# Graph attention layer followed by slice attention over 6250 nodes

A Trainium2 kernel in raw Bass, and a series of changes to it. Each change is traced through the code, then its result is given.

The nodes lie in `X` as T = 50 tiles of R = 125 rows, and the edges are packed into items of Q * 128 slots, each belonging to one tile. In the edge loop SP loads an item's slots, GpSimd gathers rows of `node_table` into one of U = 3 slots of `Gt`, and VectorE fills `V[:, u]` with a one-hot row per edge scaled by its score. TensorE transposes `V`, ScalarE takes the sign into `own_T` and later the exponential of `z`, and VectorE rewrites `V` with the resulting weights so that TensorE can sum the edges of each node into a PSUM bank. VectorE keeps the running maximum and sum, and adds a finished tile to `X`; later blocks compute the slice softmax, the sums and the output. In the edge loop the orderings between engines, and between dependent instructions of one engine, come mostly from semaphores; most of their thresholds are written as functions of the item number `i`, some of the round `k`.

## The inputs

The reference program's inputs, by name, type and shape:

~~~text
x: float32 [6250, 256]
src: int32 [100000]
dst: int32 [100000]
L0_gnn_W_layer: float32 [256, 256]
L0_gnn_b_layer: float32 [256]
L0_gnn_w_a1: float32 [1, 256]
L0_gnn_b_a1: float32 [1]
L0_gnn_w_a2: float32 [1, 256]
L0_gnn_b_a2: float32 [1]
L0_mix_wq: float32 [256, 256]
L0_mix_bq: float32 [256]
L0_mix_wk: float32 [256, 256]
L0_mix_bk: float32 [256]
L0_mix_wv: float32 [256, 256]
L0_mix_bv: float32 [256]
L0_mix_wo: float32 [256, 256]
L0_mix_bo: float32 [256]
L0_ffn_W_fx: float32 [256, 512]
L0_ffn_b_fx: float32 [512]
L0_ffn_W_x: float32 [256, 512]
L0_ffn_b_x: float32 [512]
L0_ffn_W_slice: float32 [64, 64]
L0_ffn_b_slice: float32 [64]
L0_ffn_W_q: float32 [64, 64]
L0_ffn_W_k: float32 [64, 64]
L0_ffn_W_v: float32 [64, 64]
L0_ffn_W_out: float32 [512, 256]
L0_ffn_b_out: float32 [256]
L0_ffn_temperature: float32 [1, 8, 1, 1]
~~~

## The kernel

This version passes the check below. Parts that the changes do not touch are left out, as marked.

~~~python
from contextlib import ExitStack
import concourse.bass as bass
from concourse import mybir
F32 = mybir.dt.float32
I32 = mybir.dt.int32
BF16 = mybir.dt.bfloat16
U8 = mybir.dt.uint8
ALU = mybir.AluOpType
ACT = mybir.ActivationFunctionType
AX = mybir.AxisListType.X
N = 6250
D = 256
E = 100000
R = 125
T = N // R
DC = D // 128
EP = 125
EJ = E // EP
TW = D + 2
Q = 17
CH = Q * 128
ITEMS = T + E // CH + 1
U = 3
TAIL = T % U or U
ITEMS += (TAIL - ITEMS) % U
MIN_ROUNDS, MAX_ROUNDS = (T - TAIL) // U, (ITEMS - TAIL) // U
NOBODY = 200
CHUNKS = (0, 80, 240, 480, EJ)
CW = max(hi - lo for lo, hi in zip(CHUNKS, CHUNKS[1:]))
H = 5
TA = 26
SB = 40
HEADS = 8
HD = D // HEADS
FH = 8
G = 64
INNER = FH * G
IC = INNER // 128
EPS = 1e-5
LN_EPS = 1e-5
NORM_EPS = 1e-6
SLICE_SCALE = G ** -0.5
class Arena:
    def __init__(self, tensor, start, end):
        self.tensor, self.at, self.end = tensor, start, end
    def take(self, partitions, *shape, dtype=F32):
        n = 1
        for s in shape:
            n *= s
        words = n if dtype in (F32, I32) else (n + 1) // 2 if dtype == BF16 else (n + 3) // 4
        assert self.at + words <= self.end, (self.at, words, self.end)
        ap = self.tensor[0:partitions, self.at:self.at + words]
        self.at += words
        if dtype != F32:
            ap = ap.bitcast(dtype)
        if len(shape) == 2:
            ap = ap.rearrange("p (a b) -> p a b", a=shape[0])
        if len(shape) == 3:
            ap = ap.rearrange("p (a b c) -> p a b c", a=shape[0], b=shape[1])
        return ap
def bass_gps(nc, x, src, dst, gnn_W, gnn_b, gnn_wa1, gnn_ba1, gnn_wa2, gnn_ba2,
# ... lines 62 to 64 left out
    with ctx:
        def sem(name):
            return ctx.enter_context(nc.semaphore(name))
        def row(v):
            return v.rearrange("(a d) -> a d", a=1)
        bank = [ctx.enter_context(nc.psum_tensor(f"bank{i}", [128, 512], F32)) for i in range(8)]
        X = ctx.enter_context(nc.sbuf_tensor("X", [R, T, D], F32))
        BIG_W = T * INNER
        REST_W = 14400
        big = ctx.enter_context(nc.sbuf_tensor("big", [128, BIG_W], F32))
        rest = ctx.enter_context(nc.sbuf_tensor("rest", [128, REST_W], F32))
        table = nc.dram_tensor("node_table", [N, TW], F32, kind="Internal").ap()
        slots = nc.dram_tensor("edge_slots", [(ITEMS) * CH, 2], I32, kind="Internal").ap()
# ... lines 78 to 86 left out
        WT = keep.take(128, DC, D)
# ... lines 88 to 90 left out
        with ExitStack() as _:
# ... lines 92 to 143 left out
            QT = b.take(128, DC, N)
            wq, wk, wv, wo = (b.take(128, DC, D) for _ in range(4))
            W = b.take(128, DC, D)
# ... lines 147 to 156 left out
            M = b.take(128, DC, D)
            B = b.take(128, DC, 128)
# ... lines 159 to 169 left out
            with nc.Block() as block:
                @block.sync
                def _(sp):
# ... lines 173 to 179 left out
                    for lo, hi in ((0, 112), (112, R)):
                        sp.dma_start(X[lo:hi], xv[lo:hi]).then_inc(x_in, 16)
                    def chunked(w):
                        return w.rearrange("(c p) n -> p c n", p=128)
                    def column(v):
                        return v.rearrange("(c p) -> p c", p=128)
# ... lines 186 to 239 left out
                def _(pe):
# ... lines 241 to 278 left out
                    def turn(t, u):
                        pe.wait_ge(xn_done, t + 1)
                        for c in range(DC):
                            mm = pe.transpose(bank[0][:, c * R:(c + 1) * R], xn[:, u, c * 128:(c + 1) * 128],
                                              ident[0:R, 0:R])
                        mm.then_inc(xnT_psum, 1)
                    def project(t, u, ahead):
                        pe.wait_ge(xnT_done, t + 1)
                        pe.wait_ge(av_done, 2 * t)
# ... lines 288 to 341 left out
                    def norms(t, u):
                        for c in range(DC):
                            mm = pe.matmul(bank[3 * u][:, c * R:(c + 1) * R], B[:, c, :], QT[:, c, bass.ds(t * R, R)],
                                           start=True, stop=True)
                        mm.then_inc(norm_psum, 1)
                    def mix(t):
                        pe.wait_ge(mixed, t)
                        pe.wait_ge(qn_done, t + 1)
                        for c in range(DC):
                            pe.matmul(bank[1][0:R, 0:D], qn[:, c, :], M[:, c, :], start=c == 0, stop=False)
                        pe.matmul(bank[1][0:R, 0:D], ones[0:1, 0:R], bo, start=False, stop=True).then_inc(mix_psum, 1)
                    norms(0, 0)
                    with pe.Fori(0, T // 2 - 1) as k:
# ... lines 355 to 368 left out
                def _(act):
# ... lines 370 to 378 left out
                    for c, (lo, hi) in enumerate(zip(CHUNKS[:-1], CHUNKS[1:-1])):
                        with act.Fori(0, T // H) as k:
                            for h in range(H):
                                t = H * k + h
                                act.wait_ge(scanned_s, c * T + t + 1)
                                act.copy(first[:, bass.ds(t, 1)], scanned[:, h, hi - lo - 1:hi - lo]).then_inc(carried, 1)
                    act.wait_ge(stats_done, 1)
                    act.activation(rstd, var, ACT.Sqrt).then_inc(std_done, 1)
                    def turned(t, u):
                        act.wait_ge(xnT_psum, t + 1)
                        act.copy(xnT[:, u].rearrange("p c r -> p (c r)"), bank[0][:, 0:DC * R]).then_inc(xnT_done, 1)
                    def k_and_q(t, u, ahead):
                        if ahead:
                            act.wait_ge(q_psum, t)
# ... lines 393 to 409 left out
                def _(dve):
                    n = [0]
                    def step(ins):
                        n[0] += 1
                        ins.then_inc(rk, 1)
                        dve.wait_ge(rk, n[0])
# ... lines 416 to 425 left out
                    dve.memset(signs[:, 0:1], float(EJ)).then_inc(to_count, 1)
                    dve.tensor_scalar(below, iota_r[0:EP, 0:TA], -1.0, -0.5, ALU.mult, ALU.add).then_inc(to_count, 1)
                    with dve.Fori(0, (T - TA) // 2) as k:
                        for half in range(2):
# ... lines 430 to 437 left out
                    dve.wait_ge(prefixed, 1)
                    step(dve.tensor_copy(first, bank[0][0:EP, 0:T]))
                    step(dve.tensor_copy(total, bank[1][0:EP, 0:T]))
                    step(dve.tensor_scalar(chunks_i, total, 1.0 / CH, 0.5 - 0.5 / CH, ALU.mult, ALU.add))
# ... lines 442 to 445 left out
                    step(dve.tensor_scalar(total, total, float(CH), -1.0, ALU.mult, ALU.add))
                    step(dve.tensor_tensor(first, first, total, ALU.add))
                    dve.memset(pick, 0.0).then_inc(added, H)
                    for c, (lo, hi) in enumerate(zip(CHUNKS, CHUNKS[1:])):
                        w = hi - lo
                        tiles = tile_f[:, lo:hi]
                        if c:
                            dve.wait_ge(carried, c * T)
                        with dve.Fori(0, T // H) as k:
                            g = c * T + H * k
                            dve.wait_ge(picked, g)
                            for h in range(H):
                                dve.tensor_scalar(masks[:, h, 0:w], tiles, iota_r[0:EP, bass.ds(H * k + h, 1)], None,
                                                  ALU.is_equal).then_inc(masked, 1)
                            if hi < EJ:
                                dve.wait_ge(carried, g)
                            for h in range(H):
                                dve.wait_ge(masked, g + (h + 1))
                                dve.tensor_tensor_scan(scanned[:, h, 0:w], one_row[:, 0:w], masks[:, h, 0:w],
                                                       first[:, bass.ds(H * k + h, 1)], ALU.mult,
                                                       ALU.add).then_inc(scanned_s, 1)
                            for h in range(H):
# ... lines 468 to 471 left out
                        dve.wait_ge(chunk_psum, c + 1)
                        dve.tensor_copy(place[:, lo:hi], bank[4 + c % 2][0:EP, 0:w]
                                        ).then_inc(place_ready, w // (2 * SB))
                    step(dve.tensor_tensor(cmp, begun.unsqueeze(1).to_broadcast([EP, ITEMS, T]),
                                           iota2[0:EP].unsqueeze(2).to_broadcast([EP, ITEMS, T]), ALU.is_le))
                    step(dve.tensor_reduce(item_row, cmp, AX, ALU.add))
                    dve.memset(is_same[:, 0:1], 0.0).then_inc(flags, 1)
                    dve.memset(is_last[:, 0:1], 0.0).then_inc(flags, 1)
                    dve.memset(item_tile[:, 0:1], 0).then_inc(flags, 1)
                    dve.tensor_tensor(is_same[:, 1:ITEMS], item_row[:, 1:ITEMS], item_row[:, 0:ITEMS - 1],
                                      ALU.is_equal).then_inc(flags, 1)
                    dve.tensor_tensor(is_last[:, 1:ITEMS], item_row[:, 0:ITEMS - 1], item_row[:, 1:ITEMS],
                                      ALU.is_lt).then_inc(flags, 1)
# ... lines 485 to 518 left out
                    def normalise(t, u):
                        dve.tensor_scalar(xn[:, u, 0:D], X[:, t, :], rstd[:, bass.ds(t, 1)], shift[:, bass.ds(t, 1)],
                                          ALU.mult, ALU.add).then_inc(xn_done, 1)
# ... lines 522 to 540 left out
                    with dve.Fori(0, T // 2 - 1) as k:
                        for u in range(2):
                            t = 2 * k + u
                            dve.wait_ge(table_out[1 - u], 16 * k + (16 if u else 0))
                            dve.wait_ge(kx_psum, t)
                            normalise(t + 1, 1 - u)
# ... lines 547 to 568 left out
                    def inverses(t, u):
                        dve.wait_ge(norm_psum, t + 1)
                        dve.wait_ge(qn_done, t)
                        dve.tensor_scalar(qr.rearrange("p c r -> p (c r)"), bank[3 * u][:, 0:DC * R], NORM_EPS, None,
                                          ALU.add).then_inc(norm_eps, 1)
                        dve.wait_ge(norm_eps, t + 1)
                        dve.reciprocal(qr, qr).then_inc(norm_inv, 1)
                    def divide(t):
                        dve.wait_ge(norm_inv, t + 1)
                        dve.tensor_tensor(qn, QT[:, :, bass.ds(t * R, R)], qr, ALU.mult).then_inc(qn_done, 1)
                    def add(t):
                        dve.wait_ge(mix_psum, t + 1)
                        dve.tensor_tensor(X[:, t, :], X[:, t, :], bank[1][0:R, 0:D], ALU.add).then_inc(mixed, 1)
# ... lines 582 to 600 left out
        WL = a.take(128, DC, INNER)
        bL = a.take(R, INNER)
        after_stats = a.at
        with ExitStack() as _:
            b = Arena(big, 0, BIG_W)
            Gt = b.take(128, U, Q * TW)
            V = b.take(128, U, Q, R)
            own_T = b.take(R, Q * 128, dtype=BF16)
            item = a.take(128, U, Q * 2, dtype=I32)
            score, local = a.take(128, U, Q), a.take(128, U, Q)
            most = a.take(128, R)
            WxT, Wx = a.take(G, FH, D), a.take(128, DC, INNER)
            Wsl, bx, bsl, temp = a.take(G, G), a.take(G, FH), a.take(128, G), a.take(128, FH)
            fw_in, fw_psum, fw_done = sem("fw_in"), sem("fw_psum"), sem("fw_done")
            old, new, zn, zo, mo, fade, keepf = (a.take(R, 1) for _ in range(7))
            base = a.take(R, T)
            cm = a.take(R, 2)
            left = a.take(R, 2)
            parts = a.take(R, 3, 2, dtype=BF16)
            ident16 = a.take(128, 128, dtype=BF16)
            cm_e = a.take(128, Q, 2)
            z, weight = a.take(128, Q), a.take(128, Q)
            AGG = a.take(R, D + 1)
            An, AnT, flagT = a.take(R, D + 1), a.take(128, DC, R), a.take(1, R)
            sinv = a.take(R, 1)
            GROUPS = [range(g, min(g + 4, Q)) for g in range(0, Q, 4)]
            NG = len(GROUPS)
            PARTS = [range(8), range(8, Q)]
            assert NG == 5
            bT, bMost, bCM, bAgg, bAnT, bOut = (0, 1, 2), 3, 4, 5, 7, 6
            item_in, half_gathered, rest_gathered, half_used, used = ([sem(f"{n}{u}") for u in range(U)] for n in (
                "item_in", "half_gathered", "rest_gathered", "half_used", "used"))
            (s_set, s_score, s_v, s_most, s_mostT, s_small, s_fade, s_turned, s_cm, s_cme, s_z, s_exp, s_w, s_agg, s_an,
             s_anT, s_anTc, s_out, s_x, s_stat, s_fin) = (sem(n) for n in (
                 "set_up", "scored", "v_built", "most_done", "most_turned", "small_step", "fade_done", "own_turned",
                 "cm_psum", "cm_copied", "z_step", "exp_done", "w_built", "agg_step", "an_step", "anT_psum", "anT_copied",
                 "out_psum", "x_added", "stat_done", "final_step"))
            v_turned, marked, s_temp = sem("v_turned"), sem("marked"), sem("temp_step")
            mark = a.take(1, 1)
            SM, SZ, SA = 13, 4, 3
            with nc.Block() as block:
                @block.sync
                def _(sp):
                    with nc.allow_non_contiguous_dma(reason="columns of small vectors"):
                        sp.dma_start(Wx, W_x.rearrange("(c p) n -> p c n", p=128)).then_inc(fw_in, 16)
                        sp.dma_start(Wsl, W_slice).then_inc(fw_in, 16)
                        sp.dma_start(bx, b_x.rearrange("(h j) -> j h", h=FH)).then_inc(fw_in, 16)
                        sp.dma_start(bsl, row(b_slice).to_broadcast([128, G])).then_inc(fw_in, 16)
                        sp.dma_start(temp, temperature.rearrange("a h b c -> (a b c) h").to_broadcast([128, FH])
                                     ).then_inc(fw_in, 16)
                    more = sp.value_load(rounds, min_val=MIN_ROUNDS, max_val=MAX_ROUNDS)
                    view = slots.rearrange("(c p q) w -> c p (q w)", p=128, q=Q)
                    def load(i, u):
                        sp.wait_ge(s_score, 3 * i)
                        sp.dma_start(item[:, u, :], view[bass.ds(i, 1)].rearrange("c p f -> (c p) f")
                                     ).then_inc(item_in[u], 16)
                    with sp.Fori(0, more) as k:
                        for u in range(U):
                            load(U * k + u, u)
                    for u in range(TAIL):
                        load(U * more + u, u)
                @block.gpsimd
                def _(pool):
                    more = pool.value_load(rounds, min_val=MIN_ROUNDS, max_val=MAX_ROUNDS)
                    def gather(k, u):
                        for part, (freed, gathered) in enumerate(((half_used, half_gathered), (used, rest_gathered))):
                            pool.wait_ge(freed[u], k + 1)
                            pool.wait_ge(marked, 2 * (U * k + u) + part)
                            pool.tensor_tensor(mark, iota_r[0:1, 0:1], iota_r[0:1, 0:1], ALU.add).then_inc(marked, 1)
                            if part == 0:
                                pool.wait_ge(item_in[u], 16)
                                pool.sem_clear(item_in[u])
                            for q in PARTS[part]:
                                pool.indirect_dma_start(
                                    Gt[:, u, q * TW:(q + 1) * TW], None, table,
# ... lines 676 to 683 left out
                def _(pe):
# ... lines 685 to 697 left out
                    for h in range(FH):
                        mm = pe.matmul(bank[6][:, h * G:(h + 1) * G], bx[:, h:h + 1].to_broadcast([G, 128]), Wsl,
                                       start=True, stop=True)
                    mm.then_inc(fw_psum, 1)
                    pe.wait_ge(fw_done, 8)
                    bank16 = [bank[i][0:R, 0:256].bitcast(BF16) for i in bT]
                    def upper(ap):
                        return ap.bitcast(BF16).rearrange("p (r w) -> p r w", w=2)[:, :, 1]
                    pe.wait_ge(s_set, 4)
                    def turn(i, u):
                        free = [NG * i + NG - 1, NG * i + NG, NG * i + NG, NG * i + NG + 1, NG * i + NG + 2]
                        for g, qs in enumerate(GROUPS):
                            pe.wait_ge(s_turned, free[g])
                            pe.wait_ge(s_v, Q * i + (qs[-1] + 1))
                            for j, q in enumerate(qs):
                                mm = pe.transpose(bank16[g % 3][:, j * 128:(j + 1) * 128], upper(V[:, u, q, :]), ident16)
                            mm.then_inc(v_turned, 1)
                    def turn_largest(i):
                        pe.wait_ge(s_most, i + 1)
                        pe.transpose(bank[bMost][0:R, 0:128], most, ident).then_inc(s_mostT, 1)
# ... lines 718 to 725 left out
                    def into_x(i):
                        pe.wait_ge(s_an, SA * i + SA)
                        pe.wait_ge(s_anTc, 2 * i)
                        for c in range(DC):
                            pe.transpose(bank[bAnT][:, c * R:(c + 1) * R], An[:, c * 128:(c + 1) * 128], ident[0:R, 0:R])
                        pe.transpose(bank[bAnT][0:1, 256:256 + R], An[:, D:D + 1], ident[0:R, 0:R]).then_inc(s_anT, 1)
                    def out_x(i):
                        pe.wait_ge(s_anTc, 2 * i + 2)
                        pe.wait_ge(s_x, i)
                        for c in range(DC):
                            pe.matmul(bank[bOut][0:R, 0:D], AnT[:, c, :], WT[:, c, :], start=c == 0, stop=False)
                        pe.matmul(bank[bOut][0:R, 0:D], flagT, gb_row, start=False, stop=True).then_inc(s_out, 1)
                    def sum_edges(i, u, groups):
                        for qs in groups:
                            pe.wait_ge(s_w, Q * (i + 1) + (qs[-1] + 1))
                            for q in qs:
                                mm = pe.matmul(bank[bAgg][0:R, 0:D + 1], V[:, u, q, :],
                                               Gt[:, u, q * TW:q * TW + D + 1], start=q == 0, stop=q == Q - 1)
                            if qs[-1] == PARTS[0][-1]:
                                mm.then_inc(half_used[u], 1)
                            if qs[-1] == Q - 1:
                                mm.then_inc(used[u], 1)
                    def step(i, u, ahead):
                        spread(i)
                        if ahead:
                            turn(i + 1, (u + 1) % U)
                        into_x(i)
                        out_x(i)
                        if ahead:
                            turn_largest(i + 1)
                        sum_edges(i, u, GROUPS)
# ... lines 757 to 767 left out
                def _(act):
                    more = act.value_load(rounds, min_val=MIN_ROUNDS, max_val=MAX_ROUNDS)
                    def turned(i):
                        act.wait_ge(s_cm, i)
                        for g, qs in enumerate(GROUPS):
                            w = 128 * len(qs)
                            act.wait_ge(v_turned, NG * i + (g + 1))
                            act.activation(own_T[:, g * 512:g * 512 + w], bank[bT[g % 3]][0:R, 0:256].bitcast(BF16)[:, 0:w],
                                           ACT.Sign).then_inc(s_turned, 1)
                    def turn_sums(i):
                        act.wait_ge(s_anT, i + 1)
                        act.wait_ge(s_out, i)
                        act.copy(AnT.rearrange("p c r -> p (c r)"), bank[bAnT][:, 0:DC * R]).then_inc(s_anTc, 1)
                        act.copy(flagT, bank[bAnT][0:1, 256:256 + R]).then_inc(s_anTc, 1)
                    def step(i, u, ahead):
                        act.wait_ge(s_small, SM * i + SM)
                        act.activation(fade, mo, ACT.Exp).then_inc(s_fade, 1)
                        if ahead:
                            turned(i + 1)
                        turn_sums(i)
                        act.wait_ge(s_z, SZ * i + SZ)
                        act.activation(weight, z, ACT.Exp).then_inc(s_exp, 1)
                    turned(0)
                    with act.Fori(0, more) as k:
# ... lines 792 to 797 left out
                def _(dve):
# ... lines 799 to 805 left out
                    dve.memset(Gt[:, U - 1], 0.0).then_inc(s_set, 1)
                    dve.memset(z, 0.0).then_inc(s_w, Q)
                    dve.memset(cm_e, 0.0).then_inc(s_set, 1)
                    dve.memset(AGG, 0.0).then_inc(s_fin, 1)
# ... lines 810 to 822 left out
                    dve.wait_ge(fw_psum, 2)
                    def heads(p):
                        return temp[0:p].unsqueeze(2).to_broadcast([p, FH, G])
                    def split(ap):
                        return ap.rearrange("p (h g) -> p h g", h=FH)
                    for c in range(DC):
                        dve.tensor_tensor(split(WL[:, c, :]), split(bank[4 + c][:, :]), heads(128), ALU.mult).then_inc(fw_done, 1)
                    dve.tensor_tensor(split(bL), split(bank[6][0:R, :]), bsl[0:R].unsqueeze(1).to_broadcast([R, FH, G]),
                                      ALU.add).then_inc(fw_done, 1)
                    dve.wait_ge(fw_done, 7)
                    dve.tensor_tensor(split(bL), split(bL), heads(R), ALU.mult).then_inc(fw_done, 1)
                    dve.wait_ge(fw_done, 8)
                    def add_sums(i, done, count):
                        dve.wait_ge(done, count)
                        dve.scalar_tensor_tensor(AGG, AGG, keepf, bank[bAgg][0:R, 0:D + 1], ALU.mult,
                                                 ALU.add).then_inc(s_an, 1)
                        dve.wait_ge(s_an, SA * i + 1)
                        dve.tensor_scalar(sinv, AGG[:, D:D + 1], 1e-30, None, ALU.max).then_inc(s_agg, 1)
                        dve.wait_ge(s_agg, i + 1)
                        dve.reciprocal(sinv, sinv).then_inc(s_an, 1)
                        dve.wait_ge(s_an, SA * i + 2)
                        dve.wait_ge(s_anT, i)
                        dve.tensor_scalar(An, AGG, sinv, None, ALU.mult).then_inc(s_an, 1)
                    def add_x(i):
                        tile = dve.value_load(item_tile[0:1, bass.ds(i, 1)], min_val=0, max_val=T - 1)
                        dve.wait_ge(s_out, i + 1)
                        dve.scalar_tensor_tensor(X[:, tile, :], bank[bOut][0:R, 0:D], is_last[:, bass.ds(i, 1)],
                                                 X[:, tile, :], ALU.mult, ALU.add).then_inc(s_x, 1)
                        dve.wait_ge(s_x, i + 1)
                        dve.bn_stats(stats2[:, tile, :], X[:, tile, :]).then_inc(s_stat, 1)
                    def build(i, u, k):
                        rows = Gt[:, u, :].rearrange("p (q w) -> p q w", q=Q)
                        for part, gathered in enumerate((half_gathered, rest_gathered)):
                            lo, hi = PARTS[part][0], PARTS[part][-1] + 1
                            dve.wait_ge(gathered[u], 16 * (hi - lo) * (k + 1))
                            dve.tensor_scalar(score[:, u, lo:hi], rows[:, lo:hi, D + 1], a2min, None,
                                              ALU.subtract).then_inc(s_score, 1)
                            if part == 0:
                                dve.tensor_copy(local[:, u, :], item[:, u, :].rearrange("p (q w) -> p q w", w=2)[:, :, 1]
                                                ).then_inc(s_score, 1)
                            dve.wait_ge(s_score, 3 * (i + U - 1) + 2 + part)
                            for q in PARTS[part]:
                                dve.tensor_scalar(V[:, u, q, :], iota_r[:, 0:R], local[:, u, q:q + 1],
                                                  score[:, u, q:q + 1], ALU.is_equal, ALU.mult).then_inc(s_v, 1)
                    def largest(i, u):
                        dve.wait_ge(s_v, Q * i + Q)
                        dve.wait_ge(s_mostT, i)
                        dve.tensor_reduce(most, V[:, u].rearrange("p q r -> p r q"), AX, ALU.max).then_inc(s_most, 1)
                    def maxima(i):
                        def small(j, ins):
                            ins.then_inc(s_small, 1)
                            dve.wait_ge(s_small, SM * i + j)
                        tile = dve.value_load(item_tile[0:1, bass.ds(i + 1, 1)], min_val=0, max_val=T - 1)
                        own = base[:, bass.ds(tile, 1)]
                        dve.wait_ge(s_fade, i)
                        dve.wait_ge(s_cm, i)
                        small(1, dve.tensor_tensor(old, new, is_same[:, bass.ds(i, 1)], ALU.mult))
                        dve.wait_ge(s_mostT, i + 1)
                        small(2, dve.tensor_reduce(new, bank[bMost][0:R, 0:128], AX, ALU.max))
                        small(3, dve.tensor_tensor(new, new, old, ALU.max))
                        dve.tensor_tensor(zo, own, old, ALU.add).then_inc(s_small, 1)
                        small(5, dve.tensor_tensor(zn, own, new, ALU.add))
                        dve.tensor_scalar(cm[:, 0:1], own, 0.0, None, ALU.add).then_inc(s_small, 1)
                        dve.scalar_tensor_tensor(mo, zo, 0.01, zo, ALU.mult, ALU.max).then_inc(s_small, 1)
                        small(8, dve.scalar_tensor_tensor(cm[:, 1:2], zn, 0.01, zn, ALU.mult, ALU.max))
                        dve.tensor_tensor(mo, mo, cm[:, 1:2], ALU.subtract).then_inc(s_small, 1)
                        small(10, dve.tensor_copy(parts[:, 0, :], cm))
                        small(11, dve.tensor_tensor(left, cm, parts[:, 0, :], ALU.subtract))
                        small(12, dve.tensor_copy(parts[:, 1, :], left))
                        dve.tensor_tensor(parts[:, 2, :], left, parts[:, 1, :], ALU.subtract).then_inc(s_small, 1)
                    def exponents(i, u):
                        dve.wait_ge(s_cm, i + 1)
                        dve.tensor_reduce(cm_e, bank[bCM][:, 0:6 * Q].rearrange("p (q s w) -> p q w s", q=Q, s=3), AX,
                                          ALU.add).then_inc(s_cme, 1)
                        dve.wait_ge(s_cme, i + 1)
                        dve.tensor_tensor(z, cm_e[:, :, 0], score[:, u, :], ALU.add).then_inc(s_z, 1)
                        dve.wait_ge(s_z, SZ * i + 1)
                        dve.scalar_tensor_tensor(z, z, 0.01, z, ALU.mult, ALU.max).then_inc(s_z, 1)
                        dve.wait_ge(s_z, SZ * i + 2)
                        dve.tensor_tensor(z, z, cm_e[:, :, 1], ALU.subtract).then_inc(s_z, 1)
                        dve.wait_ge(s_z, SZ * i + 3)
                        dve.tensor_scalar(z, z, 0.0, None, ALU.min).then_inc(s_z, 1)
                    def weigh(i, u):
                        dve.wait_ge(s_exp, i + 1)
                        for q in range(Q):
                            dve.tensor_scalar(V[:, u, q, :], iota_r[:, 0:R], local[:, u, q:q + 1], weight[:, q:q + 1],
                                              ALU.is_equal, ALU.mult).then_inc(s_w, 1)
                    def step(i, u, k, ahead):
                        maxima(i)
                        if ahead:
                            build(i + 1, (u + 1) % U, k + 1 if u == U - 1 else k)
                        add_sums(i, used[(u - 1) % U], k + 1 if u == 0 else k + 2)
                        exponents(i, u)
                        if ahead:
                            largest(i + 1, (u + 1) % U)
                        dve.wait_ge(s_fade, i + 1)
                        dve.tensor_tensor(keepf, fade, is_same[:, bass.ds(i, 1)], ALU.mult).then_inc(s_fin, 1)
                        weigh(i, u)
                        add_x(i)
                    build(0, 0, 0)
                    largest(0, 0)
                    with dve.Fori(0, more) as k:
                        for u in range(U):
                            step(U * k + u, u, k, True)
                    for u in range(TAIL):
                        step(U * more + u, u, more, u < TAIL - 1)
                    add_sums(U * more + TAIL, used[TAIL - 1], more + 2)
                    add_x(U * more + TAIL)
        a = Arena(rest, after_stats, REST_W)
        M2 = a.take(128, IC, D)
        mean, rstd, shift = a.take(R, T), a.take(R, T), a.take(R, T)
        after_m2 = a.at
        FB, FU = 4, 8
        SW = big[0:R, 0:T * INNER].rearrange("p (t n) -> p t n", t=T)
        with ExitStack() as _:
            var = a.take(R, T)
            y, yT = a.take(R, FU, D + 1), a.take(128, 2, DC, R)
            L = a.take(R, FB, INNER)
            top, tot, inv = a.take(R, 2, FH), a.take(R, 2, FH), a.take(R, 2, FH)
            zero_row = a.take(1, 512)
            fs = sem("fs")
            sq_in, sq_done = sem("sq_in"), sem("sq_done")
            y_done, yT_psum, yT_done, l_psum, l_done = (sem(n) for n in ("y_done", "yT_psum", "yT_done", "l_psum", "l_done"))
            l_top, l_sub, l_exp, l_tot, l_inv, sw_done, sum_psum = (sem(n) for n in (
                "l_top", "l_sub", "l_exp", "l_tot", "l_inv", "sw_done", "sum_psum"))
            zeros, sw_kept = sem("zeros"), sem("sw_kept")
            with nc.Block() as block:
                @block.tensor
                def _(pe):
                    pe.wait_ge(zeros, 3)
                    for c in range(IC):
                        pe.matmul(bank[4 + c][:, 0:D + 1], zero_row[:, 0:128], zero_row[:, 0:D + 1], start=True,
                                  stop=False, skip_group_check=True)
                    def turn(t, u):
                        pe.wait_ge(y_done, t + 1)
                        for c in range(DC):
                            mm = pe.transpose(bank[3 * (u % 2)][:, c * R:(c + 1) * R], y[:, u, c * 128:(c + 1) * 128],
                                              ident[0:R, 0:R])
                        mm.then_inc(yT_psum, 1)
                    def logits(t, u):
                        pe.wait_ge(yT_done, t + 1)
                        for c in range(DC):
                            mm = pe.matmul(bank[1 + u % 2][0:R, :], yT[:, u % 2, c, :], WL[:, c, :], start=c == 0,
                                           stop=c == DC - 1)
                        mm.then_inc(l_psum, 1)
                    def sums(t, u):
                        pe.wait_ge(sw_done, t + 2)
                        for c in range(IC):
                            mm = pe.matmul(bank[4 + c][:, 0:D + 1], L[:, u % FB, c * 128:(c + 1) * 128], y[:, u, :],
                                           start=False, stop=False, skip_group_check=True)
                        mm.then_inc(sum_psum, 1)
                    def step(t, u, ahead):
                        if ahead:
                            pe.wait_ge(yT_done, t + 1)
                            turn(t + 2, (u + 2) % FU)
                        sums(t - 1, (u - 1) % FU)
                        if ahead:
                            pe.wait_ge(l_done, t + 1)
                            logits(t + 2, (u + 2) % FU)
# ... lines 982 to 987 left out
                    for t in range(T - 2, T):
                        step(t, t % FU, False)
                    sums(T - 1, (T - 1) % FU)
                    for c in range(IC):
                        mm = pe.matmul(bank[4 + c][:, 0:D + 1], zero_row[:, 0:128], zero_row[:, 0:D + 1], start=False,
                                       stop=True, skip_group_check=True)
                    mm.then_inc(sum_psum, 1)
# ... lines 995 to 999 left out
                    def turned(t, u):
                        act.wait_ge(yT_psum, t + 1)
                        act.copy(yT[:, u % 2].rearrange("p c r -> p (c r)"), bank[3 * (u % 2)][:, 0:DC * R]
                                 ).then_inc(yT_done, 1)
                    def exp(t, u):
                        act.wait_ge(l_sub, t + 1)
                        act.activation(L[:, u], L[:, u], ACT.Exp).then_inc(l_exp, 1)
# ... lines 1007 to 1021 left out
                    def keep_sw(t, u):
                        pool.wait_ge(sw_done, t + 2)
                        pool.tensor_copy(SW[:, t, :], L[:, u]).then_inc(sw_kept, 1)
# ... lines 1025 to 1030 left out
                def _(dve):
                    n = [0]
                    def step(ins):
                        n[0] += 1
                        ins.then_inc(fs, 1)
                        dve.wait_ge(fs, n[0])
# ... lines 1037 to 1053 left out
                    def split(ap):
                        return ap.rearrange("p (h g) -> p h g", h=FH)
                    dve.memset(inv, 0.0).then_inc(sw_done, 1)
                    dve.memset(tot, 0.0).then_inc(sw_kept, 2)
                    dve.wait_ge(sw_done, 1)
                    dve.wait_ge(sw_kept, 2)
                    def normalise(t, u):
                        dve.tensor_scalar(y[:, u, 0:D], X[:, t, :], rstd[:, bass.ds(t, 1)], shift[:, bass.ds(t, 1)],
                                          ALU.mult, ALU.add).then_inc(y_done, 1)
                    def biased(t, u):
                        dve.wait_ge(l_psum, t + 1)
                        dve.tensor_tensor(L[:, u], bank[1 + u % 2][0:R, :], bL, ALU.add).then_inc(l_done, 1)
                    def maxima(t, u):
                        dve.wait_ge(l_done, t + 1)
                        dve.tensor_reduce(top[:, u % 2], split(L[:, u]), AX, ALU.max).then_inc(l_top, 1)
                    def below(t, u):
                        dve.wait_ge(l_top, t + 1)
                        dve.tensor_tensor(split(L[:, u]), split(L[:, u]),
                                          top[:, u % 2].unsqueeze(2).to_broadcast([R, FH, G]),
                                          ALU.subtract).then_inc(l_sub, 1)
                    def totals(t, u):
                        dve.wait_ge(l_exp, t + 1)
                        dve.tensor_reduce(tot[:, u % 2], split(L[:, u]), AX, ALU.add).then_inc(l_tot, 1)
                    def inverse(t, u):
                        dve.wait_ge(l_tot, t + 1)
                        dve.reciprocal(inv[:, u % 2], tot[:, u % 2]).then_inc(l_inv, 1)
                    def divide(t, u):
                        dve.wait_ge(l_inv, t + 1)
                        dve.tensor_tensor(split(L[:, u]), split(L[:, u]),
                                          inv[:, u % 2].unsqueeze(2).to_broadcast([R, FH, G]),
                                          ALU.mult).then_inc(sw_done, 1)
                    for t in range(3):
# ... lines 1086 to 1088 left out
                    below(0, 0)
                    def soften(t, i, ahead=True, further=True):
                        u, v = i % FB, (i + 1) % FB
                        if ahead:
                            dve.wait_ge(sum_psum, t)
                            dve.wait_ge(sw_kept, t)
# ... lines 1095 to 1097 left out
                        totals(t, u)
                        if ahead:
                            maxima(t + 1, v)
                        inverse(t, u)
                        if ahead:
                            below(t + 1, v)
                        divide(t, u)
# ... lines 1105 to 1110 left out
        with ExitStack() as _:
# ... lines 1112 to 1120 left out
            P, PT = a.take(G, INNER), sT
# ... lines 1122 to 1127 left out
                def _(sp):
                    for to, of in ((Wfx, W_fx.rearrange("(c p) n -> p c n", p=128)), (bfx, row(b_fx)), (Wq, W_q), (Wk, W_k),
                                   (Wv, W_v), (Wo, W_out.rearrange("(h c) d -> c h d", h=FH))):
                        sp.dma_start(to, of).then_inc(aw_in, 16)
                def head(h, of=None):
                    return slice(h * G, (h + 1) * G)
# ... lines 1134 to 1173 left out
                def _(act):
                    act.wait_ge(ad, 12)
                    act.activation(P, P, ACT.Exp, scale=SLICE_SCALE).then_inc(ae, 1)
# ... lines 1177 to 1179 left out
                    def step(ins):
                        n[0] += 1
                        ins.then_inc(ad, 1)
                        dve.wait_ge(ad, n[0])
                    def split(ap_):
                        return ap_.rearrange("p (h g) -> p h g", h=FH)
# ... lines 1186 to 1222 left out
        with ExitStack() as _:
# ... lines 1224 to 1231 left out
            with nc.Block() as block:
                @block.sync
                def _(sp):
                    sp.dma_start(bout, row(b_out).to_broadcast([R, D])).then_inc(bo_in, 16)
                    with sp.Fori(0, T // 2) as k:
                        for u in range(2):
# ... lines 1238 to 1243 left out
                def _(pool):
                    for t in range(2):
                        pool.tensor_copy(sw_in[:, t], SW[:, t, :]).then_inc(sw_here, 1)
                    with pool.Fori(0, T // 2 - 1) as k:
                        for u in range(2):
                            t = 2 * k + u
                            pool.wait_ge(swT_psum, t + 1)
                            pool.tensor_copy(sw_in[:, u], SW[:, t + 2, :]).then_inc(sw_here, 1)
                @block.tensor
                def _(pe):
                    def turn(t, u):
                        pe.wait_ge(sw_here, t + 1)
                        for c in range(IC):
                            mm = pe.transpose(bank[u][:, c * R:(c + 1) * R], sw_in[:, u, c * 128:(c + 1) * 128],
                                              ident[0:R, 0:R])
                        mm.then_inc(swT_psum, 1)
                    def out_of(t, u):
                        pe.wait_ge(swT_done, t + 1)
                        for c in range(IC):
                            mm = pe.matmul(bank[2 + u][0:R, 0:D], swT[:, u, c, :], M2[:, c, :], start=c == 0,
                                           stop=c == IC - 1)
                        mm.then_inc(o_psum, 1)
                    turn(0, 0)
                    with pe.Fori(0, (T - 2) // FU) as k:
                        for i in range(FU):
                            t, u = FU * k + i, i % 2
                            pe.wait_ge(swT_done, t)
                            turn(t + 1, 1 - u)
                            pe.wait_ge(o_sum, FU * k + (i - 1) if i else FU * k)
                            out_of(t, u)
                    pe.wait_ge(swT_done, T - 2)
# ... lines 1275 to 1280 left out
                    def turned(t, u):
                        act.wait_ge(swT_psum, t + 1)
                        act.copy(swT[:, u].rearrange("p c r -> p (c r)"), bank[u][:, 0:IC * R]).then_inc(swT_done, 1)
# ... lines 1284 to 1301 left out
_INS = ["x", "src", "dst", "L0_gnn_W_layer", "L0_gnn_b_layer", "L0_gnn_w_a1", "L0_gnn_b_a1", "L0_gnn_w_a2",
# ... lines 1303 to 1305 left out
def kernel(**inputs):
# ... lines 1307 to 1312 left out
    for name in _INS:
        a = _np.ascontiguousarray(inputs[name])
        arrays[f"in_{name}_dram"] = a
        args.append(nc.dram_tensor(f"in_{name}_dram", a.shape, _mybir.dt.from_np(a.dtype), kind="ExternalInput").ap())
    result = nc.dram_tensor("out_dram", (N, D), F32, kind="ExternalOutput").ap()
# ... lines 1318 to 1321 left out
~~~

## The check

Each version is built for the chip and then run in the instruction-level simulator with its race detector on. The run must end, and the outputs must be finite and agree with the reference within bounds. A version can fail by a data race (a PSUM bank conflict among them), a semaphore race, a deadlock, NaN or inf, wrong values, a read of memory that it has not written, or a refusal by the build. The simulator fills memory that was never written with NaN and refuses most reads of bytes that still belong to an earlier tile.

## Change 1, to the kernel above

~~~diff
--- before.py
+++ after.py
@@ -636,6 +636,7 @@
                  "cm_psum", "cm_copied", "z_step", "exp_done", "w_built", "agg_step", "an_step", "anT_psum", "anT_copied",
                  "out_psum", "x_added", "stat_done", "final_step"))
             v_turned, marked, s_temp = sem("v_turned"), sem("marked"), sem("temp_step")
+            s_eq = sem("own_rows_marked")
             mark = a.take(1, 1)
             SM, SZ, SA = 13, 4, 3
             with nc.Block() as block:
@@ -850,7 +851,11 @@
                                                  X[:, tile, :], ALU.mult, ALU.add).then_inc(s_x, 1)
                         dve.wait_ge(s_x, i + 1)
                         dve.bn_stats(stats2[:, tile, :], X[:, tile, :]).then_inc(s_stat, 1)
-                    def build(i, u, k):
+                    def own_rows(u, lo, hi):
+                        return dve.tensor_tensor(V[:, u, lo:hi, :], iota_r[:, 0:R].unsqueeze(1).to_broadcast([128, hi - lo, R]),
+                                                 local[:, u, lo:hi].unsqueeze(2).to_broadcast([128, hi - lo, R]),
+                                                 ALU.is_equal)
+                    def build(i, u, k, first=False):
                         rows = Gt[:, u, :].rearrange("p (q w) -> p q w", q=Q)
                         for part, gathered in enumerate((half_gathered, rest_gathered)):
                             lo, hi = PARTS[part][0], PARTS[part][-1] + 1
@@ -861,9 +866,11 @@
                                 dve.tensor_copy(local[:, u, :], item[:, u, :].rearrange("p (q w) -> p q w", w=2)[:, :, 1]
                                                 ).then_inc(s_score, 1)
                             dve.wait_ge(s_score, 3 * (i + U - 1) + 2 + part)
-                            for q in PARTS[part]:
-                                dve.tensor_scalar(V[:, u, q, :], iota_r[:, 0:R], local[:, u, q:q + 1],
-                                                  score[:, u, q:q + 1], ALU.is_equal, ALU.mult).then_inc(s_v, 1)
+                            own_rows(u, lo, hi).then_inc(s_eq, 1)
+                            dve.wait_ge(s_eq, part + 1 if first else 3 * i + part)
+                            dve.tensor_tensor(V[:, u, lo:hi, :], V[:, u, lo:hi, :],
+                                              score[:, u, lo:hi].unsqueeze(2).to_broadcast([128, hi - lo, R]),
+                                              ALU.mult).then_inc(s_v, hi - lo)
                     def largest(i, u):
                         dve.wait_ge(s_v, Q * i + Q)
                         dve.wait_ge(s_mostT, i)
@@ -902,11 +909,15 @@
                         dve.tensor_tensor(z, z, cm_e[:, :, 1], ALU.subtract).then_inc(s_z, 1)
                         dve.wait_ge(s_z, SZ * i + 3)
                         dve.tensor_scalar(z, z, 0.0, None, ALU.min).then_inc(s_z, 1)
-                    def weigh(i, u):
+                    def weigh(i, u, ahead):
+                        own_rows(u, 0, Q).then_inc(s_eq, 1)
                         dve.wait_ge(s_exp, i + 1)
-                        for q in range(Q):
-                            dve.tensor_scalar(V[:, u, q, :], iota_r[:, 0:R], local[:, u, q:q + 1], weight[:, q:q + 1],
-                                              ALU.is_equal, ALU.mult).then_inc(s_w, 1)
+                        dve.wait_ge(s_eq, 3 * i + (5 if ahead else 3))
+                        for part in PARTS:
+                            lo, hi = part[0], part[-1] + 1
+                            dve.tensor_tensor(V[:, u, lo:hi, :], V[:, u, lo:hi, :],
+                                              weight[:, lo:hi].unsqueeze(2).to_broadcast([128, hi - lo, R]),
+                                              ALU.mult).then_inc(s_w, hi - lo)
                     def step(i, u, k, ahead):
                         maxima(i)
                         if ahead:
@@ -917,9 +928,9 @@
                             largest(i + 1, (u + 1) % U)
                         dve.wait_ge(s_fade, i + 1)
                         dve.tensor_tensor(keepf, fade, is_same[:, bass.ds(i, 1)], ALU.mult).then_inc(s_fin, 1)
-                        weigh(i, u)
+                        weigh(i, u, ahead)
                         add_x(i)
-                    build(0, 0, 0)
+                    build(0, 0, 0, first=True)
                     largest(0, 0)
                     with dve.Fori(0, more) as k:
                         for u in range(U):
~~~

The per-edge-slot `tensor_scalar` loops in `build` and `weigh` become `own_rows` comparisons, over one part in `build` and all Q in `weigh`, followed by in-place multiplies, ordered by a new semaphore `s_eq`. Two things are to be checked: whether each `s_eq` threshold equals the increments issued up to the comparison it guards, and whether every reader of `V[:, u]` for item `i` has finished before `weigh` issues `own_rows` ahead of its `s_exp` wait.

Each `own_rows` call adds 1 to `s_eq`. The opening `build(0, 0, 0, first=True)` makes two calls and waits for 1 and then 2 through `part + 1 if first`. Every `step` with `ahead` true adds two calls in `build(i + 1, ...)` and one in `weigh`, so the count on entering step i is 3i + 2. Its `build` waits for 3(i + 1) = 3i + 3 and then 3i + 4, and `weigh` waits for 3i + 5. On the last item no `build` runs and the single call makes 3i + 3. Every threshold equals the count including the comparison just issued, so the multiply behind it reads finished data.

Besides the multiplies in `build`, which `largest(i)` waits for through `s_v`, two printed readers use `V[:, u]` before `weigh`. The transposes in `turn` raise `v_turned`; ScalarE waits for all NG of item i in `turned(i)` before it computes `fade`, and VectorE waits for `s_fade` at i + 1 before `weigh`. The reduction in `largest(i)` raises `s_most`, `turn_largest` waits for that, and `maxima(i)` waits for the resulting `s_mostT`. Both readers have ended when `own_rows` writes.

Verdict: it passes the check.

Result: the version passed the check.

## Change 2, on top of change 1

~~~diff
--- before.py
+++ after.py
@@ -912,7 +912,7 @@
                     def weigh(i, u, ahead):
                         own_rows(u, 0, Q).then_inc(s_eq, 1)
                         dve.wait_ge(s_exp, i + 1)
-                        dve.wait_ge(s_eq, 3 * i + (5 if ahead else 3))
+                        dve.wait_ge(s_eq, 3 * i + (6 if ahead else 3))
                         for part in PARTS:
                             lo, hi = part[0], part[-1] + 1
                             dve.tensor_tensor(V[:, u, lo:hi, :], V[:, u, lo:hi, :],
~~~

The `s_eq` threshold that `weigh` waits for when `ahead` is true goes from `3 * i + 5` to `3 * i + 6`. Two things are to be checked: whether the increments issued by `build` and `weigh` up to that wait bring `s_eq` to `3 * i + 6`, and whether the `3 * i + 3` threshold of the last item matches the count there.

Only `own_rows` calls raise `s_eq`, by 1 each, and all of them are issued by VectorE. The opening `build` makes two, so the count is 2 on entering step 0. MIN_ROUNDS is (50 - 2) // 3 = 16, so step 0 runs inside the loop with `ahead` true: `build(1, ...)` brings the count to 4 and the `own_rows` in `weigh(0, ...)` to 5. The wait is for 3 * 0 + 6 = 6. The sixth call is in `build(2, ...)` of step 1, which stands behind this wait in the same stream, so VectorE never passes.

The rest stops behind it. `s_w` holds Q = 17 from the memset of `z`, and TensorE's `sum_edges(0, ...)` wants 17 + 4 = 21, which only the blocked multiplies provide. ScalarE enters step 1 and waits for `s_small` at 13 + 13 = 26, while `maxima(0)` has given 13 and `maxima(1)` follows the blocked `weigh`. SP's further loads wait on `s_score`, which next rises in `build(2, ...)`.

For the last item the count is 3i + 2 + 1, equal to its threshold, but execution never gets past item 0.

Verdict: it deadlocks.

Result: the version deadlocked.

~~~text
DeadlockException: Deadlock detected!
simulate(): machine quiescent with 41 timeline(s) still parked — deadlock:
  core 0 I-2609: parked on DeviceAcquire { device: Engine { engine: PE, component: WAIT_STAGE }, role: OTHER, parts: DeviceParts { mask: 65535, mode: 0 } }
  core 0 I-2609: parked on SemWait { wait: SyncWait { sync_type: semaphore, id: 184, ant_name: Some("w_built"), wait_mode: sem_ge_reg, wait_value: None, wait_reg: Some("PE_tmp_2544") }, receive_overhead_ns: 29 }
  core 0 I-2610: parked on DeviceAcquire { device: Engine { engine: PE, component: WAIT_STAGE }, role: OTHER, parts: DeviceParts { mask: 65535, mode: 0 } }
  core 0 I-2611: parked on DeviceAcquire { device: Engine { engine: PE, component: WAIT_STAGE }, role: OTHER, parts: DeviceParts { mask: 65535, mode: 0 } }
[cut]
~~~

## Change 3, on top of change 1

~~~diff
--- before.py
+++ after.py
@@ -855,7 +855,7 @@
                         return dve.tensor_tensor(V[:, u, lo:hi, :], iota_r[:, 0:R].unsqueeze(1).to_broadcast([128, hi - lo, R]),
                                                  local[:, u, lo:hi].unsqueeze(2).to_broadcast([128, hi - lo, R]),
                                                  ALU.is_equal)
-                    def build(i, u, k, first=False):
+                    def build(i, u, k):
                         rows = Gt[:, u, :].rearrange("p (q w) -> p q w", q=Q)
                         for part, gathered in enumerate((half_gathered, rest_gathered)):
                             lo, hi = PARTS[part][0], PARTS[part][-1] + 1
@@ -912,7 +912,7 @@
                     def weigh(i, u, ahead):
                         own_rows(u, 0, Q).then_inc(s_eq, 1)
                         dve.wait_ge(s_exp, i + 1)
-                        dve.wait_ge(s_eq, 3 * i + (5 if ahead else 3))
+                        dve.wait_ge(s_eq, 3 * i + (6 if ahead else 3))
                         for part in PARTS:
                             lo, hi = part[0], part[-1] + 1
                             dve.tensor_tensor(V[:, u, lo:hi, :], V[:, u, lo:hi, :],
@@ -930,7 +930,7 @@
                         dve.tensor_tensor(keepf, fade, is_same[:, bass.ds(i, 1)], ALU.mult).then_inc(s_fin, 1)
                         weigh(i, u, ahead)
                         add_x(i)
-                    build(0, 0, 0, first=True)
+                    build(0, 0, 0)
                     largest(0, 0)
                     with dve.Fori(0, more) as k:
                         for u in range(U):
~~~

The parameter `first` leaves the signature of `build` and its opening call, and the `ahead` threshold on `s_eq` in `weigh` becomes `3 * i + 6`. Two things are to be checked: whether the remaining `first` in `build` resolves to a value that selects the right `s_eq` threshold for each item, and whether `s_eq` can reach `3 * i + 6` when `weigh` waits.

The body of `build` still evaluates `part + 1 if first else 3 * i + part`. With no parameter, `first` is the enclosing function's name, the tile used earlier in `dve.tensor_copy(first, bank[0][0:EP, 0:T])`. That is an object and counts as true, so the thresholds are 1 and 2 for every item. For item 0 they equal the counts. Entering step 0 the count is already 2; `build(1, 1, 0)` then issues `own_rows(1, 0, 8)`, which makes 3, and waits for 1. That wait is already satisfied, so the multiply reads `V[:, 1, 0:8, :]` while nothing orders it after the comparison. The Trainium skill's VectorE page says the drain between two operations on that engine does not protect a read-after-write; a semaphore between them does.

The `ahead` threshold in `weigh(0, ...)` is 3 * 0 + 6 = 6, whereas two calls from the opening, two from `build(1, ...)` and its own make 5, and the sixth lies behind the wait. That is a second fault, a hang. It is met later, because in `step` the call of `build` precedes `weigh`: the unordered read of slot 1 happens first.

Verdict: it fails with a data race.

Result: the version failed with a data race.

~~~text
RaceCondition: Single-core race (core 0)
READ(big) without proper synchronization with prior op WRITE(big) which is DVE instruction #1439, but this READ is only synchronized with DVE instructions through #1438.
Prior Instruction I-3462 : DVE TensorTensor wait:S[scored]>=R[DVE_tmp_3459] out=[dt.float32@big_set+15283:[[25600, 128], [1, 1000]]] in=[dt.float32@rest_set+256:[[14400, 128], [0, 8], [1, 125]], dt.float32@rest_set+3556:[[14400, 128], [1, 8], [0, 125]]] op=AluOpType.is_equal  update:S[own_rows_marked]++1
Current Instruction I-3464 : DVE TensorTensor out=[dt.float32@big_set+15283:[[25600, 128], [1, 1000]]] in=[dt.float32@big_set+15283:[[25600, 128], [1, 1000]], dt.float32@rest_set+3505:[[14400, 128], [1, 8], [0, 125]]] op=AluOpType.mult  update:S[v_built]+=8
~~~
